# A change to a kernel

A Trainium2 kernel in raw Bass. Each change is traced through the code before it is run; then its result is given, and at the end why.

## The inputs

From the reference program:

~~~python
kernel_name = 'mk_seq_preln_d1_jaxref_r8_a874c9'
~~~

The reference program's inputs, by name, type and shape:

~~~text
L0_attn_x: float32 [4, 1024, 128]
L0_attn_Wq: float32 [128, 128]
L0_attn_bq: float32 [128]
L0_attn_Wk: float32 [128, 128]
L0_attn_bk: float32 [128]
L0_attn_Wv: float32 [128, 128]
L0_attn_bv: float32 [128]
L0_attn_Wo: float32 [128, 128]
L0_attn_bo: float32 [128]
L0_ffn_Wqkv: float32 [6, 128, 3072]
L0_ffn_q_scale: float32 [6, 64]
L0_ffn_k_scale: float32 [6, 64]
L0_ffn_Wo: float32 [6, 1024, 128]
L0_ffn_ln_g: float32 [6, 128]
L0_ffn_ln_b: float32 [6, 128]
L0_ffn_W1: float32 [6, 128, 682]
L0_ffn_b1: float32 [6, 682]
L0_ffn_W2: float32 [6, 341, 128]
L0_ffn_b2: float32 [6, 128]
~~~

## The kernel

This version passes the check below. Parts that the changes do not touch are left out, as marked.

~~~python
from contextlib import ExitStack
import numpy as np
import concourse.bass as bass
from concourse import mybir
F32 = mybir.dt.float32
F32R = mybir.dt.float32r
I32 = mybir.dt.int32
BF16 = mybir.dt.bfloat16
ACT = mybir.ActivationFunctionType
ALU = mybir.AluOpType
AX = mybir.AxisListType.X
P = 128
B, N, C = 4, 1024, 128
TPB = N // P
NT = B * TPB
# ... lines 16 to 20 left out
INNER = H * D
F = int(C * 4 * 2 / 3)
FB = [(0, 128), (128, 128), (256, F - 256)]
W1_COLS = F + FB[2][0] + P
FT = 4
NG = NT // FT
# ... lines 27 to 30 left out
RING_BANKS = 4
# ... lines 32 to 37 left out
NEWTON_OPS = 12
def rotary_constants():
    f = np.float32
    half = np.arange(0, D, 2, dtype=f)
# ... lines 42 to 46 left out
    scale = np.power(base[None], power[:, None], dtype=f)
    scale = np.concatenate([scale, scale], -1)
# ... lines 49 to 72 left out
def build(nc, consts, at, x, Wq, bq, Wk, bk, Wv, bv, Wo, bo, Wqkv, q_scale, k_scale, Wout,
          ln_g, ln_b, W1, b1, W2, b2, out):
    ctx = ExitStack()
    with ctx:
        def sb(name, shape, dt=F32):
            return ctx.enter_context(nc.sbuf_tensor(name, shape, dt))
        def sem(name):
            return ctx.enter_context(nc.semaphore(name))
        qk_ps = ctx.enter_context(nc.psum_tensor("qk_ps", [P, INNER], F32))
        s_ps = ctx.enter_context(nc.psum_tensor("s_ps", [P, 2, 512], F32))
        ring = ctx.enter_context(nc.psum_tensor("ring", [P, RING_BANKS, 512], F32))
        q_ps = qk_ps
        k_ps = ring[:, 2:4, :].rearrange("p a c -> p (a c)")
# ... lines 86 to 89 left out
        ident = const("ident")
# ... lines 91 to 93 left out
        x_tok = sb("x_tok", [P, (B * (TPB + 1) + 1) * C])
# ... lines 95 to 109 left out
        w1 = sb("w1", [P, W1_COLS])
        w2 = sb("w2", [P, 3, C])
        b1_col = sb("b1_col", [P, 2, 3])
        ln_col = sb("ln_col", [P, 2])
# ... lines 114 to 119 left out
        by_cos = sb("by_cos", [P, 2, INNER])
# ... lines 121 to 131 left out
        probs = sb("probs", [P, 2, QUADS, 2, 4, WIN])
        psum_row = sb("psum_row", [P, H])
        rrow = sb("rrow", [P, H])
# ... lines 135 to 147 stand in the diff
        late = 2 * INNER - W1_COLS - FT * P
        w1_hi, w1_lo = [parts[:, late:late + W1_COLS] for parts in (wqk_hi, wqk_lo)]
        xnT_hi, xnT_lo = [[parts[:, c:c + FT * P] for c in (late - FT * P, late + W1_COLS)]
# ... lines 151 to 156 left out
        qfT = by_cos[:, 0, :]
        kf, o0 = tiles4(by_cos[:, 1, 0:512]), tiles4(by_cos[:, 1, 512:1024])
# ... lines 159 to 162 left out
        cst_in, rotary_in, x0_in, x_in, w0_in, wqk_in, wv_in, wo_in, sc_in, w1_in, w2_in, b1_in, ln_in, b2_in = [
            sem(n) for n in ("cst_in", "rotary_in", "x0_in", "x_in", "w0_in", "wqk_in", "wv_in", "wo_in", "sc_in", "w1_in",
                             "w2_in", "b1_in", "ln_in", "b2_in")]
        out_done = sem("out_done")
        zeroed = sem("zeroed")
        consts_ready = sem("consts_ready")
        w0T_ps_ready, w0T_ready = sem("w0T_ps_ready"), sem("w0T_ready")
        x_ready = sem("x_ready")
        counts_tiles = []
        xs_in = [sem(f"xs_in{a}") for a in range(2)]
        def tile_sem(name, n=None):
            sems = [sem(name if n is None else f"{name}{i}") for i in range(n or 1)]
            counts_tiles.extend(sems)
            return sems[0] if n is None else sems
        x_mid = tile_sem("x_mid")
        norm_f, norm_h, norm_g = [
            {n: tile_sem(f"{stage}_{n}") for n in ("sums", "centred", "squared", "var", "half_var", "seed", "rsqrt")}
# ... lines 180 to 185 left out
        wvT_ps, wvT_ready, wvo_ps, wvo_ready = [sem(n) for n in ("wvT_ps", "wvT_ready", "wvo_ps", "wvo_ready")]
        tables_ready = sem("tables_ready")
        wq_hi_ready, wq_ready = sem("wq_hi_ready"), sem("wq_ready")
        xsT_ps, xsT_ready, xsT_hi_ready, xsT_lo_ready = [
            tile_sem(n) for n in ("xsT_ps", "xsT_ready", "xsT_hi_ready", "xsT_lo_ready")]
        projected, squared, summed, read, added = [
            {qk: tile_sem(f"{qk}_{n}") for qk in "qk"} for n in ("projected", "squared", "summed", "read", "added")]
        norm_step = sem("norm_step")
        k_rotated = tile_sem("k_rotated")
        qT_ps, qT_ready, kT_ps = [tile_sem(n, 2) for n in ("qT_ps", "qT_ready", "kT_ps")]
        kT_ready = {rows: tile_sem(f"kT_{rows}", 2) for rows in ("low", "high")}
        s_ready, max_done, bias_ready, exp_done, rrow_ready, p_normed = [
            tile_sem(n, 2) for n in ("s_ready", "max_done", "bias_ready", "exp_done", "rrow_ready", "p_normed")]
        pT_ps, pT_ready = [tile_sem(n, 2) for n in ("pT_ps", "pT_ready")]
# ... lines 200 to 206 stand in the diff
        final_ready = sem("final_ready")
        block = ctx.enter_context(nc.Block())
        def slot(i):
            return i + (i >> 3) + 1
        low_rows, high_rows = slice(0, D), slice(D, P)
# ... lines 212 to 219 stand in the diff
        def heads(ap, n=H):
            return ap.rearrange("p (h d) -> p h d", h=n)
        RING_USES = (("xsT", 0), ("qT0", 1), ("vo3", 2), ("vo1", 1), ("o", 3), ("vo2", 1), ("vo0", 1), ("kT0", 1),
# ... lines 223 to 227 left out
        def schedule(loop, step, depth, n, after_loop=None):
            turns = (n - depth) // 2
            for k in range(depth):
                step(k, k % 2, None)
            with loop(0, turns) as it:
                for r in range(2):
                    step(depth + r, (depth + r) % 2, it)
            k = depth + 2 * turns
            if after_loop:
# ... lines 237 to 246 stand in the diff
        def there(k, it, s, n=NT):
            return it is not None or 0 <= k - s < n
        def projection_banks(qk, k, s):
            return s_ps[:, :, :].rearrange("p a c -> p (a c)") if k == s and qk == "k" else qk_ps[:, :]
        def front_group(k, it, s):
            return k - s if it is None else 2 * it + (k - s)
        def done(T):
            return passed(T + 1)
        def passed(n):
            return n + CREDIT
        def ahead(engine, value):
            engine.compute_val(value)
            return value
        @block.tensor
        def _(pe):
            mm = nc.tensor.matmul
# ... lines 263 to 283 left out
            def step(k, par, it):
                def numerators(s):
# ... lines 286 to 290 left out
                    for t in range(FT):
                        bank = q_ps[:, 512:1024] if t < 2 else s_ps[:, 1, :]
# ... lines 293 to 296 left out
                def transposed(s):
                    if not there(k, it, s, NG):
                        return
                    G = front_group(k, it, s)
                    pe.wait_ge(f_xnT, done(G - 1))
                    pe.wait_ge(f_xn, done(G))
                    for t in range(FT):
                        last = nc.tensor.transpose(ring[:, 0, t * P:(t + 1) * P], xn4[:, t, :], ident)
                    last.then_inc(f_xnT_ps, 1)
# ... lines 306 to 356 left out
            with pe.Fori(0, DEPTH) as l:
                pe.wait_ge(x_ready, NT * l + NT)
                pe.wait_ge(wvo_ready, WVO_ROUNDS * l + WVO_ROUNDS)
                pe.wait_ge(wq_ready, 2 * l + 2)
                def freed(use, T):
                    if use == "xsT":
                        pe.wait_ge(xsT_ready, done(T))
                        pe.wait_ge(xsT_lo_ready, done(T))
                    elif use == "o":
                        pe.wait_ge(x_mid, done(T))
                    elif use[0] == "q":
                        pe.wait_ge(qT_ready[int(use[2])], done(T))
                    elif use[0] == "k":
                        pe.wait_ge(kT_ready["low"][int(use[2])], done(T))
                        pe.wait_ge(kT_ready["high"][int(use[2])], done(T))
                    elif use[0] == "p":
                        pe.wait_ge(pT_ready[int(use[2])], done(T))
# ... lines 374 to 379 stand in the diff
                        b = ring_bank((par - s) % 2, use)
                        if last_use[b]:
                            freed(*last_use[b])
                        last_use[b] = use, T0 - s
                        return ring[:, b, :]
                    def xs_transposed(s):
                        if not there(k, None, s):
                            return
                        t, T, a = t0 - s, T0 - s, (par - s) % 2
                        r = bank("xsT", s)
                        pe.wait_ge(xs_in[a], 24 * NT * l + 48 * (t >> 1) + 48)
                        nc.tensor.transpose(r[:, 0:P], xs[:, a, :], ident).then_inc(xsT_ps, 1)
                    def project(qk, n, s):
# ... lines 393 to 397 left out
                        if k > s + 1:
                            pe.wait_ge(read["k" if qk == "q" else "q"], done(T - 1 if qk == "q" else T))
                        elif k == s + 1:
                            pe.wait_ge(read["q"], done(T - 1 if qk == "q" else T))
                        cols = slice(INNER * (qk == "k") + n * 512, INNER * (qk == "k") + (n + 1) * 512)
# ... lines 403 to 408 left out
                    def transposed(qk, half, s):
                        if not there(k, None, s):
                            return
                        T = T0 - s
                        r = bank(f"{qk}T{half}", s)
                        pe.wait_ge(k_rotated if qk == "k" else added["q"], done(T))
                        for p in range(4):
                            c = (4 * half + p) * P
                            last = nc.tensor.transpose(r[:, p * P:(p + 1) * P],
                                                       qk_rot[:, 1 if qk == "k" else 0, c:c + P], ident)
                        last.then_inc((kT_ps if qk == "k" else qT_ps)[half], 1)
# ... lines 420 to 468 left out
                    def output(s):
# ... lines 470 to 477 left out
                        for n in range(2 * QUADS):
                            quad, side = n // 2, n % 2
                            for w in range(NW):
                                at_w = (NW * a + w - 1 + side) % (2 * NW)
                                last = mm(r[WIN * w:WIN * (w + 1), 0:C], pT[:, quad, side, WIN * w:WIN * (w + 1)],
                                          vo[:, at_w, quad * C:(quad + 1) * C],
                                          start=(n == 0), stop=(n == 2 * QUADS - 1))
# ... lines 485 to 496 stand in the diff
                    project("k", 0, 0)
                    project("k", 1, 0)
                    transposed("q", 1, 1)
                    transposed("k", 1, 1)
                    scores(0, 1)
                    probs_transposed(0, 2)
# ... lines 503 to 553 stand in the diff
                pe.wait_ge(g_xnT, done(NG * l + NG - 1))
                wv_transposed(0, l + 1)
                down(NG - 2, 0)
                up(NG - 1, 1, 1)
                pe.wait_ge(wvT_ready, 2 * l + 3)
                wv_transposed(1, l + 1)
                up(NG - 1, 1, 2)
                wvo_product(0, l + 1)
                down(NG - 1, 1, 0, FT // 2)
                wvo_product(1, l + 1)
                down(NG - 1, 1, FT // 2, FT)
# ... lines 565 to 567 left out
        def _(dve):
            v = nc.vector
            def rsqrt(y, src, t, h, first, steps, base):
# ... lines 571 to 582 left out
                def op(i):
                    if i:
                        dve.wait_ge(steps, base + i)
                    ops[i]().then_inc(steps, 1)
# ... lines 587 to 589 left out
            def centred(src, dst, sums, n, norm):
                v.tensor_reduce(sums, src, AX, ALU.add).then_inc(norm["sums"], 1)
                dve.wait_ge(norm["sums"], done(n))
                v.scalar_tensor_tensor(dst, wide(sums), -1.0 / C, src, ALU.mult, ALU.add).then_inc(norm["centred"], 1)
            def deviation(squares, half_var, y, n, norm):
                dve.wait_ge(norm["squared"], done(n))
                v.tensor_reduce(half_var, squares, AX, ALU.add).then_inc(norm["var"], 1)
                dve.wait_ge(norm["var"], done(n))
                v.tensor_scalar(half_var, half_var, 0.5 / C, 0.5 * EPS, ALU.mult, ALU.add).then_inc(norm["half_var"], 1)
                dve.wait_ge(norm["half_var"], done(n))
                v.tensor_scalar(y.bitcast(I32), half_var.bitcast(I32), -0.5, RSQRT_MAGIC - 2 ** 22, ALU.mult,
                                ALU.add).then_inc(norm["seed"], 1)
            def scaled(xc, dst, y, n, norm):
                dve.wait_ge(norm["rsqrt"], passed(NEWTON_OPS * (n + 1)))
                return v.tensor_tensor(dst, xc, wide(y), ALU.mult)
# ... lines 605 to 617 left out
            def step(k, par, it):
# ... lines 619 to 695 left out
                def x_normalised(s):
# ... lines 697 to 700 left out
                    scaled(x_centred, xn4[:, :, :], ln_rs[:, 0, 2, :], G, norm_f).then_inc(f_xn, 1)
                def stack_input(s):
# ... lines 703 to 705 left out
                    scaled(x1_centred, x_cols(G * FT, FT), ln_rs[:, 1, 2, :], G, norm_h).then_inc(x_ready, FT)
# ... lines 707 to 716 left out
                stack_input(5)
            schedule(dve.Fori, step, 6, n=NG)
# ... lines 719 to 740 stand in the diff
                        return v.tensor_copy(out_, in_)
                    def k_evacuated(which, half, s):
                        if not there(k, None, s):
                            return
                        t, T, a = t0 - s, T0 - s, (par - s) % 2
                        rows, n = (low_rows, 0) if which == "low" else (high_rows, 1)
                        off = P * a
                        dve.wait_ge(s_ready[half], done(T - 1))
                        dve.wait_ge(kT_ps[half], done(T))
                        copy(kT[rows, 4 * half:4 * half + 4, n, off:off + P],
                             ring[rows, ring_bank(a, f"kT{half}"), :].rearrange("p (n t) -> p n t", n=4)
                             ).then_inc(kT_ready[which][half], 1)
                    def vo_evacuated(w, s):
# ... lines 754 to 758 left out
                        copy(vo[:, NW * a + w, :], ring[:, ring_bank(a, f"vo{w}"), :]).then_inc(vo_ready[w], 1)
                    def xsT_lower(s):
# ... lines 761 to 764 left out
                        v.tensor_tensor(xsT_lo[:, a, :], ring[:, ring_bank(a, "xsT"), 0:P], xsT_hi[:, a, :].bitcast(F32),
                                        ALU.subtract).then_inc(xsT_lo_ready, 1)
                    def row_reciprocals(half, s):
                        if not there(k, None, s):
                            return
                        T, h = T0 - s, slice(8 * half, 8 * half + 8)
                        dve.wait_ge(p_normed[half], done(T - 1))
                        dve.wait_ge(exp_done[half], done(T))
                        v.reciprocal(rrow[:, h], psum_row[:, h]).then_inc(rrow_ready[half], 1)
# ... lines 774 to 800 left out
                    def inverse_norms(i0, i1, s):
# ... lines 802 to 807 left out
                        if i0 <= 1 < i1:
                            dve.wait_ge(k_rotated, done(T - 2))
                            for half in range(2):
                                dve.wait_ge(exp_done[half], done(T - 2))
# ... lines 812 to 823 left out
                    def softmax_bias(half, s):
# ... lines 825 to 827 left out
                        dve.wait_ge(exp_done[half], done(T - 1))
                        dve.wait_ge(norm_step, RSQRT_OPS * T + RSQRT_OPS)
                        dve.wait_ge(max_done[half], done(T))
                        v.scalar_tensor_tensor(nbias[:, h], smax[:, h], -1.0, rnorm[:, a, h], ALU.mult,
                                               ALU.mult).then_inc(bias_ready[half], 1)
                    def residual(s):
                        if not there(k, None, s):
                            return
                        t, T, a = t0 - s, T0 - s, (par - s) % 2
                        x_old = x_tok[:, bass.ds(ahead(dve, slot(t) * C), C)]
                        dve.wait_ge(o_ps, done(T))
                        v.tensor_tensor(x_old, ring[:, ring_bank(a, "o"), 0:C], x_old, ALU.add).then_inc(x_mid, 1)
                    xsT_lower(0)
                    sum_of_squares("k", 1)
# ... lines 842 to 851 stand in the diff
                    rotate("q", 0, 0)
# ... lines 853 to 863 stand in the diff
                    maxima(0, 1)
                    rotate("k", 1, 0)
                    softmax_bias(0, 1)
                def lower(u, par):
                    U = NG * l + u
                    dve.wait_ge(g_xnT_hi, done(U))
                    v.tensor_tensor(xnT_lo[par], xnT[:, :], xnT_hi[par].bitcast(F32),
                                    ALU.subtract).then_inc(g_xnT_lo, 1)
                def hidden(u, par, i):
                    U = NG * l + u
                    c, n = FB[i]
                    dve.wait_ge(g_down, done(U - 1 if i else U - 2))
                    dve.wait_ge(g_up, passed(6 * U + 2 * i + 2))
                    dve.wait_ge(g_gelu, passed(3 * U + i + 1))
                    v.scalar_tensor_tensor((hid[:, i, :] if i else hid_first[par])[0:n, :], up_banks[i][0][0:n, :], b1_col[0:n, 0, i:i + 1],
                                           gate[0:n, i, :], ALU.add, ALU.mult).then_inc(g_hid, 1)
                def x_new(u):
                    U = NG * l + u
                    tiles = x_cols(u * FT, FT)
                    dve.wait_ge(g_xb, done(U))
                    dve.wait_ge(g_down, done(U))
                    v.tensor_tensor(tiles, ring[:, 1, :].rearrange("p (t c) -> p t c", t=FT),
                                    xb[:, :, :], ALU.add).then_inc(x_ready, FT)
                def step4(u, par, ahead1, ahead2, ahead3):
                    hidden(u, par, 1)
                    hidden(u, par, 2)
                    if ahead2:
# ... lines 891 to 914 stand in the diff
                tiles = x_keep[:, b * TPB:(b + 1) * TPB, :]
                v.tensor_tensor(tiles, tiles, x_cols(b * TPB, TPB), ALU.add).then_inc(final_ready, 1)
        @block.scalar
        def _(act):
# ... lines 919 to 921 left out
            copy(w0T[:, :, :].rearrange("p a c -> p (a c)"), ring[:, 0, :]).then_inc(w0T_ready, 1)
            def wvT_evacuated(half, layer):
                act.wait_ge(wvT_ps, 2 * layer + half + 1)
                copy(wvT[:, 4 * half:4 * half + 4, :].rearrange("p a c -> p (a c)"),
                     ring[:, 0, :]).then_inc(wvT_ready, 1)
            def wvo_evacuated(r, layer):
                act.wait_ge(wvo_ps, WVO_ROUNDS * layer + r + 1)
                copy(wvo[:, :, r, :], ring[:, wvo_banks[r], :].rearrange("p (a c) -> p a c", a=4)).then_inc(wvo_ready, 1)
            def wqk_upper(layer, part):
                cols = slice(late, 2 * INNER) if part else slice(0, late)
                act.wait_ge(wqk_in, 16 * layer + 16)
                copy(wqk_hi[:, cols], wqk[:, cols]).then_inc(wq_hi_ready, 1)
            act.wait_ge(w0_in, 128)
            nc.scalar.activation(bq_minus[:, :], bq_col[:, :], ACT.Copy, scale=-1.0)
            def step(k, par, it):
                def normalised_evacuated(s):
# ... lines 938 to 942 left out
                    copy(xnT[:, :], ring[:, 0, :]).then_inc(f_xnT, 1)
                def squared(src, dst, norm, s):
# ... lines 945 to 994 left out
            with act.Fori(0, DEPTH) as l:
                def step(k):
# ... lines 997 to 1006 left out
                    def k_evacuated(which, half, s):
# ... lines 1008 to 1011 left out
                        off = P * a
# ... lines 1013 to 1053 left out
                    def exponentials(h0, s):
# ... lines 1055 to 1061 left out
                        for h in (h0, h0 + 1):
                            c = h % 8 * 2 * WIN
                            last = nc.scalar.activation(
                                probs[:, a, h // 4, :, h % 4, :],
                                s_ps[:, half, c:c + 2 * WIN].rearrange("p (s c) -> p s c", s=2), ACT.Exp,
                                scale=rnorm[:, a, h:h + 1], bias=nbias[:, h:h + 1],
                                accum_out=psum_row[:, h:h + 1])
                        if h0 % 8 == 6:
                            last.then_inc(exp_done[half], 1)
# ... lines 1071 to 1085 left out
                    vo_evacuated(0, 1)
                    square("k", 0)
                    k_evacuated("low", 1, 1)
# ... lines 1089 to 1105 stand in the diff
                    copy(xnT_hi[par], xnT[:, :]).then_inc(g_xnT_hi, 1)
                def gelu(u, i):
                    U = NG * l + u
                    c, n = FB[i]
                    act.wait_ge(g_hid, passed(3 * U + i - 2))
                    act.wait_ge(g_up, passed(6 * U + 2 * i + 1))
                    nc.scalar.activation(gate[0:n, i, :], up_banks[i][1][0:n, :], ACT.Gelu,
                                         bias=b1_col[0:n, 1, i:i + 1]).then_inc(g_gelu, 1)
                def w1_upper():
# ... lines 1115 to 1128 stand in the diff
                    gelu(u, 2)
                    gelu(u + 1, 0)
                    if ahead3:
                        squared4(u + 3, 1 - par)
# ... lines 1133 to 1142 stand in the diff
                wqk_upper(l + 1, 0)
                gelu(NG - 1, 1)
                wvT_evacuated(1, l + 1)
                gelu(NG - 1, 2)
                wvo_evacuated(0, l + 1)
                act.wait_ge(g_up, passed(6 * (NG * l + NG)))
# ... lines 1149 to 1151 left out
        @block.gpsimd
        def _(pool):
            g = nc.gpsimd
            g.memset(x_tok[:, :], 0.0).then_inc(zeroed, 1)
            g.memset(vo[:, 2 * NW - 1, :], 0.0).then_inc(zeroed, 1)
            def newton(rs, three_halves=three_halves[:, :]):
                _, half_var, y, t, _ = (rs[:, i, :] for i in range(5))
                ops = [
                    lambda: g.tensor_tensor(t, y, y, ALU.mult),
                    lambda: g.tensor_tensor(t, t, half_var, ALU.mult),
                    lambda: g.tensor_tensor(t, three_halves, t, ALU.subtract),
                    lambda: g.tensor_tensor(y, y, t, ALU.mult),
                ] * 3
                assert len(ops) == NEWTON_OPS
                return ops
            def inverse_deviations(*norms):
                for i in range(NEWTON_OPS):
                    for rs, n, norm in norms:
                        if i == 0:
                            pool.wait_ge(norm["seed"], done(n))
                        else:
                            pool.wait_ge(norm["rsqrt"], passed(NEWTON_OPS * n + i))
                        newton(rs)[i]().then_inc(norm["rsqrt"], 1)
            def step(k, par, it):
                def x_and_bias(s):
                    if not there(k, it, s, NG):
                        return
                    G = front_group(k, it, s)
                    pool.wait_ge(f_x1, done(G - 1))
                    g.tensor_tensor(xb[:, :, :], x_keep[:, bass.ds(G * FT, FT), :],
                                    bo_row[:, :].unsqueeze(1).broadcast_to([P, FT, C]), ALU.add).then_inc(f_xb, 1)
# ... lines 1183 to 1196 left out
            def wqk_lower(layer, part):
                cols = slice(late, 2 * INNER) if part else slice(0, late)
# ... lines 1199 to 1209 left out
            with pool.Fori(0, DEPTH) as l:
                def step(k):
# ... lines 1212 to 1222 left out
                    def add_rotated(qk, s):
# ... lines 1224 to 1228 left out
                        pool.wait_ge(read[qk], done(T))
                        g.tensor_tensor(qk_rot[:, n, :], by_cos[:, n, :], by_sin[:, n, :], ALU.add).then_inc(added[qk], 1)
                    def normalise_k(s):
# ... lines 1232 to 1237 left out
                        g.tensor_tensor(kk, kk, rnorm[:, a, H:2 * H].unsqueeze(2).broadcast_to([P, H, D]),
                                        ALU.mult).then_inc(k_rotated, 1)
                    add_rotated("q", 0)
                    add_rotated("k", 0)
# ... lines 1242 to 1270 stand in the diff
                tables(l + 1)
                x_and_bias(NG - 2)
                x_and_bias(NG - 1)
                for part in range(2):
                    wqk_lower(l + 1, part)
        @block.sync
        def _(sp):
            def load(dst, src, done):
                sp.dma_start(dst, src).then_inc(done, 16)
# ... lines 1280 to 1294 left out
            for s in counts_tiles:
                sp.sem_inc(s, CREDIT)
# ... lines 1297 to 1299 left out
            sp.wait_ge(zeroed, 4)
# ... lines 1301 to 1314 left out
            def attention_tokens(l, t, a, written=None):
                here, previous = x_cols(t), x_tok[:, bass.ds((slot(t) - 1) * C, C)]
                lo, hi = slice(0, C // 2), slice(C // 2, C)
                before = ahead(sp, done(NT * l + t - 2))
                if written is not None:
                    written = ahead(sp, written)
                    sp.wait_ge(x_ready, written)
                sp.wait_ge(xsT_ps, before)
                load(xs[:, a, lo], here[:, lo], xs_in[a])
                load(xs[1:P, a, hi], here[0:P - 1, hi], xs_in[a])
                load(xs[0:1, a, hi], previous[P - 1:P, hi], xs_in[a])
            for a in range(2):
                attention_tokens(0, a, a, FT)
            with sp.Fori(0, DEPTH) as l:
                layer = bass.ds(l, 1)
                sp.wait_ge(x_ready, NT * l + NT)
                load(w1[:, 0:2 * F], W1[layer, :, :].rearrange("l c n -> (l c) n"), w1_in)
                wd = W2[layer, :, :].rearrange("l n c -> (l n) c")
                load(w2[:, 0:2, :], wd[0:2 * P, :].rearrange("(i p) c -> p i c", p=P), w2_in)
                load(w2[0:F - 2 * P, 2, :], wd[2 * P:F, :], w2_in)
                bias = b1[layer, :].rearrange("l n -> (l n)")
                for j in range(2):
                    for i, (c, n) in enumerate(FB):
                        load(b1_col[0:n, j, i:i + 1], col(bias[j * F + c:j * F + c + n]), b1_in)
                load(ln_col[:, 0:1], col(ln_g[layer, :].rearrange("l n -> (l n)")), ln_in)
                load(ln_col[:, 1:2], col(ln_b[layer, :].rearrange("l n -> (l n)")), ln_in)
                load(b2_row[:, :], row(b2[layer, :].rearrange("l n -> (l n)")), b2_in)
                after = (l + 1) % DEPTH
                sp.wait_ge(tables_ready, l + 1)
                scales(after)
# ... lines 1345 to 1374 stand in the diff
                sp.wait_ge(xs_in[a], 24 * NT * DEPTH + 48)
            for b in range(B):
                sp.wait_ge(final_ready, b + 1)
                sp.dma_start(out[b].rearrange("(t p) c -> p t c", p=P),
                             x_keep[:, b * TPB:(b + 1) * TPB, :]).then_inc(out_done, 16)
            sp.wait_ge(out_done, 16 * B)
# ... lines 1381 to 1397 left out
~~~

## The check

Each version is built for the chip and then run in the instruction-level simulator with its race detector on. The run must end, and the outputs must be finite and agree with the reference within bounds. A version can fail by a data race, a semaphore race, a deadlock, NaN or inf, wrong values, a read of memory that it has not written, or a refusal by the build. The simulator fills memory that was never written with NaN and refuses most reads of bytes that still belong to an earlier tile.

## Change 1, to the kernel above

~~~diff
--- before.py
+++ after.py
@@ -135,13 +135,15 @@
         pT = sb("pT", [P, QUADS, 2, P])
         vo = sb("vo", [P, 2 * NW, QUADS * C])
         xn4 = sb("xn4", [P, FT, C])
+        xs4_first = sb("xs4_first", [P, 2, FT * C])
         ln_rs = sb("ln_rs", [P, 2, 5, FT])
         three_halves = sb("three_halves", [P, FT])
         xnT = sb("xnT", [P, FT * P])
         xb = sb("xb", [P, FT, C])
         gate = by_sin[:, :, :].rearrange("p a n -> p (a n)")[:, 0:3 * FT * P].rearrange("p (a n) -> p a n", a=3)
         hid = sb("hid", [P, 3, FT * P])
-        xs4_pair = by_cos[:, :, 0:FT * C].rearrange("p a (t c) -> p a t c", t=FT)
+        xs4_late = by_cos[:, :, :].rearrange("p a (b n) -> p (a b) n", b=2)
+        xs4 = [(xs4_first[:, i, :] if i < 2 else xs4_late[:, i - 2, :]).rearrange("p (t c) -> p t c", t=FT) for i in range(6)]
         squares4 = squares[:, 0:FT * C].rearrange("p (t c) -> p t c", t=FT)
         hid_first = [hid[:, 0, :], squares[:, FT * C:2 * FT * C]]
         probs_flat = probs[:, :, :, :, :, :].rearrange("p a b c d e -> p (a b c d e)")
@@ -200,7 +202,7 @@
         vo_ps, vo_ready = [tile_sem(n, NW) for n in ("vo_ps", "vo_ready")]
         o_ps = tile_sem("o_ps")
         w1_hi_ready, w1_ready = sem("w1_hi_ready"), sem("w1_ready")
-        g_xs = [sem(f"g_xs{par}") for par in range(2)]
+        g_xs = [sem(f"g_xs{i}") for i in range(6)]
         g_xn, g_xnT_ps, g_xnT, g_xnT_hi, g_xnT_lo, g_xb = [
             tile_sem(n) for n in ("g_xn", "g_xnT_ps", "g_xnT", "g_xnT_hi", "g_xnT_lo", "g_xb")]
         g_up, g_gelu, g_hid, g_down = [tile_sem(n) for n in ("g_up", "g_gelu", "g_hid", "g_down")]
@@ -212,8 +214,10 @@
         def x_cols(i, tiles=1, lo=0, n=C):
             view = x_tok[:, bass.ds((slot(i)) * C, tiles * C)]
             return view.rearrange("p (t c) -> p t c", c=C)[:, :, lo:lo + n] if tiles > 1 or n < C else view
-        up_banks = [(q_ps[:, 0:512], q_ps[:, 512:1024]), (k_ps[:, 0:512], k_ps[:, 512:1024]),
-                    (s_ps[:, 0, :], s_ps[:, 1, :])]
+        up_banks = [(q_ps[:, 0:512], q_ps[:, 512:1024]), (s_ps[:, 0, :], s_ps[:, 1, :]),
+                    (k_ps[:, 0:512], k_ps[:, 512:1024])]
+        def xs4_buffer(u):
+            return u % 6
         wvo_banks = (0, 0, 2, 3)
         def halves(ap):
             return ap.rearrange("p (h x j) -> p h x j", h=H, x=2)
@@ -237,10 +241,10 @@
                 after_loop(k)
             for k in range(k, n + depth):
                 step(k, k % 2, None)
-        def every_tile(step, depth, before_last=None):
+        def every_tile(step, depth, before={}):
             for k in range(NT + depth):
-                if before_last and k == NT + depth - 1:
-                    before_last()
+                if k in before:
+                    before[k]()
                 step(k)
         def tile_numbers(l, k):
             return k, NT * l + k
@@ -374,6 +378,44 @@
                     else:
                         pe.wait_ge(vo_ready[int(use[2])], done(T))
                 last_use = [None] * RING_BANKS
+                def transpose4(u):
+                    U = NG * l + u
+                    pe.wait_ge(g_xnT, done(U - 1))
+                    pe.wait_ge(g_xn, done(U))
+                    for t in range(FT):
+                        last = nc.tensor.transpose(ring[:, 1 if u < 2 else 0, t * P:(t + 1) * P], xn4[:, t, :], ident)
+                    last.then_inc(g_xnT_ps, 1)
+                def up(u, par, i):
+                    U = NG * l + u
+                    pe.wait_ge(g_hid, passed(3 * U + i - 2))
+                    if u == 0 and i == 0:
+                        pe.wait_ge(read["k"], done(NT * l + NT - 1))
+                        pe.wait_ge(w1_ready, l + 1)
+                    if u == 0 and i == 1:
+                        for half in range(2):
+                            pe.wait_ge(exp_done[half], done(NT * l + NT - 1))
+                    if i == 0:
+                        pe.wait_ge(g_xnT_hi, done(U))
+                        pe.wait_ge(g_xnT_lo, done(U))
+                    c, n = FB[i]
+                    for j, off in ((1, F + c), (0, c)):
+                        cols, bank = slice(off, off + P), up_banks[i][j]
+                        mm(bank, w1_hi[:, cols], xnT_hi[par], start=True, stop=False)
+                        mm(bank, w1_hi[:, cols], xnT_lo[par], start=False, stop=False)
+                        mm(bank, w1_lo[:, cols], xnT_hi[par], start=False, stop=True).then_inc(g_up, 1)
+                def down(u, par, t0=0, t1=FT):
+                    U = NG * l + u
+                    if t0 == 0:
+                        pe.wait_ge(w2_in, 32 * l + 32)
+                        pe.wait_ge(x_ready, FT * U + NT)
+                        pe.wait_ge(g_hid, passed(3 * U + 3))
+                    for t in range(t0, t1):
+                        for i in range(3):
+                            block = hid[:, i, :] if i else hid_first[par]
+                            last = mm(ring[:, 1, t * C:(t + 1) * C], block[:, t * P:(t + 1) * P], w2[:, i, :],
+                                      start=(i == 0), stop=(i == 2))
+                    if t1 == FT:
+                        last.then_inc(g_down, 1)
                 def step(k):
                     (t0, T0), par = tile_numbers(l, k), k % 2
                     def bank(use, s):
@@ -485,12 +527,20 @@
                         last.then_inc(o_ps, 1)
                     xs_transposed(0)
                     transposed("q", 0, 1)
+                    if k == NT + 1:
+                        freed(*last_use[1])
+                        transpose4(0)
                     scores(1, 2)
                     values(3, 2)
                     project("q", 0, 0)
                     project("q", 1, 0)
                     values(1, 1)
+                    if k == NT + 2:
+                        up(0, 0, 1)
                     output(3)
+                    if k == NT + 1:
+                        up(0, 0, 0)
+                        transpose4(1)
                     values(2, 1)
                     values(0, 1)
                     transposed("k", 0, 1)
@@ -503,51 +553,19 @@
                     probs_transposed(1, 2)
                 every_tile(step, 3)
                 pe.wait_ge(x_mid, done(NT * l + NT - 1))
-                pe.wait_ge(w1_ready, l + 1)
-                pe.wait_ge(w2_in, 32 * l + 32)
-                def transpose4(u):
-                    U = NG * l + u
-                    pe.wait_ge(g_xnT, done(U - 1))
-                    pe.wait_ge(g_xn, done(U))
-                    for t in range(FT):
-                        last = nc.tensor.transpose(ring[:, 0, t * P:(t + 1) * P], xn4[:, t, :], ident)
-                    last.then_inc(g_xnT_ps, 1)
-                def up(u, par, i):
-                    U = NG * l + u
-                    pe.wait_ge(g_hid, passed(3 * U + i - 2))
-                    if i == 0:
-                        pe.wait_ge(g_xnT_hi, done(U))
-                        pe.wait_ge(g_xnT_lo, done(U))
-                    c, n = FB[i]
-                    for j, off in ((1, F + c), (0, c)):
-                        cols, bank = slice(off, off + P), up_banks[i][j]
-                        mm(bank, w1_hi[:, cols], xnT_hi[par], start=True, stop=False)
-                        mm(bank, w1_hi[:, cols], xnT_lo[par], start=False, stop=False)
-                        mm(bank, w1_lo[:, cols], xnT_hi[par], start=False, stop=True).then_inc(g_up, 1)
-                def down(u, par, t0=0, t1=FT):
-                    U = NG * l + u
-                    if t0 == 0:
-                        pe.wait_ge(x_ready, FT * U + NT)
-                        pe.wait_ge(g_hid, passed(3 * U + 3))
-                    for t in range(t0, t1):
-                        for i in range(3):
-                            block = hid[:, i, :] if i else hid_first[par]
-                            last = mm(ring[:, 1, t * C:(t + 1) * C], block[:, t * P:(t + 1) * P], w2[:, i, :],
-                                      start=(i == 0), stop=(i == 2))
-                    if t1 == FT:
-                        last.then_inc(g_down, 1)
-                transpose4(0)
-                transpose4(1)
-                up(0, 0, 0)
-                with pe.Fori(0, (NG - 2) // 2) as it:
-                    for par in range(2):
-                        u = 2 * it + par
-                        up(u, par, 1)
-                        up(u, par, 2)
-                        up(u + 1, 1 - par, 0)
-                        down(u, par, 0, FT // 2)
-                        transpose4(u + 2)
-                        down(u, par, FT // 2, FT)
+                up(0, 0, 2)
+                up(1, 1, 0)
+                down(0, 0, 0, FT // 2)
+                transpose4(2)
+                down(0, 0, FT // 2, FT)
+                for u in range(1, NG - 2):
+                    par = u % 2
+                    up(u, par, 1)
+                    up(u, par, 2)
+                    up(u + 1, 1 - par, 0)
+                    down(u, par, 0, FT // 2)
+                    transpose4(u + 2)
+                    down(u, par, FT // 2, FT)
                 up(NG - 2, 0, 1)
                 up(NG - 2, 0, 2)
                 up(NG - 1, 1, 0)
@@ -719,22 +737,24 @@
             with dve.Fori(0, DEPTH) as l:
                 dve.wait_ge(tables_ready, l + 1)
                 def centre(u, par):
-                    x4 = xs4_pair[:, par]
-                    dve.wait_ge(g_xs[par], 24 * NG * l + 48 * (u >> 1) + 48)
-                    centred(x4, x4, ln_rs[:, par, 0, :], NG * l + u, norm_g)
-                def squared_early(u):
+                    b = xs4_buffer(u)
+                    dve.wait_ge(g_xs[b], 48 * (l * (2 if b < NG - 6 else 1) + u // 6) + 48)
+                    centred(xs4[b], xs4[b], ln_rs[:, par, 0, :], NG * l + u, norm_g)
+                def squared_early(u, into):
                     U = NG * l + u
-                    if u:
+                    if u == 0:
+                        dve.wait_ge(g_xnT_ps, done(U - 1))
+                    else:
                         dve.wait_ge(norm_g["var"], done(U - 1))
                     dve.wait_ge(norm_g["centred"], done(U))
-                    v.tensor_tensor(squares4, xs4_pair[:, u], xs4_pair[:, u], ALU.mult).then_inc(norm_g["squared"], 1)
-                def variance4(u, par):
-                    deviation(squares4, ln_rs[:, par, 1, :], ln_rs[:, par, 2, :], NG * l + u, norm_g)
+                    v.tensor_tensor(into, xs4[xs4_buffer(u)], xs4[xs4_buffer(u)], ALU.mult).then_inc(norm_g["squared"], 1)
+                def variance4(u, par, squared4=squares4):
+                    deviation(squared4, ln_rs[:, par, 1, :], ln_rs[:, par, 2, :], NG * l + u, norm_g)
                 def normalised(u, par):
                     U = NG * l + u
                     dve.wait_ge(g_xnT_ps, done(U - 1))
-                    counted = U + 1 if isinstance(u, int) and u == 0 else U
-                    scaled(xs4_pair[:, par], xn4[:, :, :], ln_rs[:, par, 2, :], counted, norm_g).then_inc(g_xn, 1)
+                    counted = U + 1 if u == 0 else U
+                    scaled(xs4[xs4_buffer(u)], xn4[:, :, :], ln_rs[:, par, 2, :], counted, norm_g).then_inc(g_xn, 1)
                 def step(k):
                     (t0, T0), par = tile_numbers(l, k), k % 2
                     def copy(out_, in_):
@@ -842,10 +862,13 @@
                     maxima(1, 2)
                     inverse_norms(0, 1, 1)
                     softmax_bias(1, 2)
+                    if NT - 5 <= k < NT - 3:
+                        centre(k - (NT - 5), k - (NT - 5))
+                        squared_early(k - (NT - 5), xn4[:, :, :])
+                        variance4(k - (NT - 5), k - (NT - 5), xn4[:, :, :])
                     if k == NT + 1:
-                        centre(0, 0)
-                        squared_early(0)
-                        variance4(0, 0)
+                        lower(0, 0)
+                        normalised(1, 1)
                     inverse_norms(1, 6, 1)
                     row_reciprocals(0, 2)
                     inverse_norms(6, RSQRT_OPS, 1)
@@ -853,11 +876,12 @@
                     rotate("q", 1, 0)
                     vo_evacuated(2, 1)
                     residual(3)
+                    row_reciprocals(1, 2)
                     if k == NT + 1:
-                        centre(1, 1)
-                        squared_early(1)
-                        variance4(1, 1)
-                    row_reciprocals(1, 2)
+                        lower(1, 1)
+                        centre(2, 0)
+                        squared_early(2, squares4)
+                        variance4(2, 0)
                     k_evacuated("low", 0, 1)
                     sum_of_squares("q", 0)
                     rotate("k", 0, 0)
@@ -891,24 +915,17 @@
                         normalised(u + 2, par)
                     if ahead3:
                         centre(u + 3, 1 - par)
+                    if ahead1:
+                        hidden(u + 1, 1 - par, 0)
+                    if ahead3:
                         variance4(u + 3, 1 - par)
                     if ahead2:
                         lower(u + 2, par)
-                    if ahead1:
-                        hidden(u + 1, 1 - par, 0)
                     x_new(u)
-                every_tile(step, 3, before_last=lambda: normalised(0, 0))
+                every_tile(step, 3, {NT + 1: lambda: normalised(0, 0)})
                 dve.wait_ge(b1_in, 96 * l + 96)
-                normalised(1, 1)
-                lower(0, 0)
-                lower(1, 1)
-                centre(2, 0)
-                variance4(2, 0)
                 hidden(0, 0, 0)
-                with dve.Fori(0, (NG - 4) // 2) as it:
-                    for par in range(2):
-                        step4(2 * it + par, par, True, True, True)
-                for u in range(NG - 4, NG):
+                for u in range(NG):
                     step4(u, u % 2, u + 1 < NG, u + 2 < NG, u + 3 < NG)
             dve.wait_ge(x_ready, NT * (DEPTH + 1))
             for b in range(B):
@@ -1089,17 +1106,20 @@
                     q_evacuated(1, 1)
                     k_evacuated("high", 1, 1)
                     p_evacuated(0, 2)
+                    if k == NT + 1:
+                        transposed(1)
+                        upper(1, 1)
                     p_evacuated(1, 2)
                 def squared4(u, par):
                     U = NG * l + u
                     act.wait_ge(norm_g["var"], done(U - 1))
                     act.wait_ge(norm_g["centred"], done(U))
-                    nc.scalar.activation(squares4, xs4_pair[:, par], ACT.Square).then_inc(norm_g["squared"], 1)
+                    nc.scalar.activation(squares4, xs4[xs4_buffer(u)], ACT.Square).then_inc(norm_g["squared"], 1)
                 def transposed(u):
                     U = NG * l + u
                     act.wait_ge(g_xnT_lo, done(U - 1))
                     act.wait_ge(g_xnT_ps, done(U))
-                    nc.scalar.activation(xnT[:, :], ring[:, 0, :], ACT.Identity, scale=ln_col[:, 0:1],
+                    nc.scalar.activation(xnT[:, :], ring[:, 1 if u < 2 else 0, :], ACT.Identity, scale=ln_col[:, 0:1],
                                          bias=ln_col[:, 1:2]).then_inc(g_xnT, 1)
                 def upper(u, par):
                     act.wait_ge(g_xnT, done(NG * l + u))
@@ -1115,14 +1135,13 @@
                     act.wait_ge(w1_in, 16 * l + 16)
                     act.wait_ge(projected["k"], done(NT * l + NT - 1))
                     copy(w1_hi, w1[:, :]).then_inc(w1_hi_ready, 1)
-                every_tile(step, 2, before_last=w1_upper)
-                act.wait_ge(ln_in, 32 * l + 32)
+                def first_group():
+                    w1_upper()
+                    act.wait_ge(ln_in, 32 * l + 32)
+                    transposed(0)
+                    upper(0, 0)
+                every_tile(step, 2, {NT + 1: first_group})
                 act.wait_ge(b1_in, 96 * l + 96)
-                transposed(0)
-                upper(0, 0)
-                transposed(1)
-                upper(1, 1)
-                squared4(2, 0)
                 gelu(0, 0)
                 def step4(u, par, ahead2, ahead3):
                     gelu(u, 1)
@@ -1133,10 +1152,7 @@
                     if ahead2:
                         transposed(u + 2)
                         upper(u + 2, par)
-                with act.Fori(0, (NG - 4) // 2) as it:
-                    for par in range(2):
-                        step4(2 * it + par, par, True, True)
-                for u in range(NG - 4, NG - 1):
+                for u in range(NG - 1):
                     step4(u, u % 2, u + 2 < NG, u + 3 < NG)
                 wvT_evacuated(0, l + 1)
                 act.wait_ge(g_up, passed(6 * (NG * l + NG - 1)))
@@ -1242,29 +1258,30 @@
                     normalise_k(0)
                     normalise(0, 1)
                     normalise(1, 1)
-                every_tile(step, 1)
                 def group_rsqrt(u, par):
                     inverse_deviations((ln_rs[:, par], NG * l + u, norm_g))
                 def x_and_bias(u):
                     pool.wait_ge(x_ready, NT * l + FT * u + NT)
                     g.tensor_tensor(xb[:, :, :], x_cols(u * FT, FT),
                                     b2_row[:, :].unsqueeze(1).broadcast_to([P, FT, C]), ALU.add).then_inc(g_xb, 1)
-                pool.wait_ge(norm_g["seed"], done(NG * l + 1))
-                both = newton(ln_rs[:, :, :, :].rearrange("p a i t -> p i a t"),
-                              three_halves[:, :].unsqueeze(1).broadcast_to([P, 2, FT]))
-                for i, op in enumerate(both):
-                    if i:
-                        pool.wait_ge(norm_g["rsqrt"], passed(NEWTON_OPS * NG * l + 2 * i))
-                    op().then_inc(norm_g["rsqrt"], 2)
-                pool.wait_ge(w1_hi_ready, l + 1)
-                g.tensor_tensor(w1_lo, w1[:, :], w1_hi.bitcast(F32), ALU.subtract).then_inc(w1_ready, 1)
+                def first_rsqrts():
+                    pool.wait_ge(norm_g["seed"], done(NG * l + 1))
+                    both = newton(ln_rs[:, :, :, :].rearrange("p a i t -> p i a t"),
+                                  three_halves[:, :].unsqueeze(1).broadcast_to([P, 2, FT]))
+                    for i, op in enumerate(both):
+                        if i:
+                            pool.wait_ge(norm_g["rsqrt"], passed(NEWTON_OPS * NG * l + 2 * i))
+                        op().then_inc(norm_g["rsqrt"], 2)
+                def w1_lower():
+                    pool.wait_ge(w1_hi_ready, l + 1)
+                    g.tensor_tensor(w1_lo, w1[:, :], w1_hi.bitcast(F32), ALU.subtract).then_inc(w1_ready, 1)
+                every_tile(step, 1, {NT - 2: first_rsqrts, NT: w1_lower})
                 pool.wait_ge(b2_in, 16 * l + 16)
+                group_rsqrt(2, 0)
                 pool.wait_ge(x_mid, done(NT * l + NT - 1))
-                group_rsqrt(2, 0)
-                with pool.Fori(0, (NG - 4) // 2) as it:
-                    for par in range(2):
-                        x_and_bias(2 * it + par)
-                        group_rsqrt(2 * it + par + 3, 1 - par)
+                for u in range(NG - 4):
+                    x_and_bias(u)
+                    group_rsqrt(u + 3, (u + 1) % 2)
                 x_and_bias(NG - 4)
                 group_rsqrt(NG - 1, 1)
                 x_and_bias(NG - 3)
@@ -1345,30 +1362,32 @@
                 with sp.Fori(0, NT // 2 - 1) as it:
                     for a in range(2):
                         attention_tokens(l, (2 * it + 2) + a, a)
-                def ffn_tokens(u, par):
+                def ffn_tokens(u):
                     here, before = x_cols(u * FT, FT), x_tok[:, bass.ds((slot(u * FT) - 1) * C, FT * C)]
                     before = before.rearrange("p (t c) -> p t c", c=C)
-                    x4, lo, hi = xs4_pair[:, par], slice(0, C // 2), slice(C // 2, C)
+                    b, lo, hi = xs4_buffer(u), slice(0, C // 2), slice(C // 2, C)
                     tokens = ahead(sp, done(NT * l + FT * u + FT - 1))
-                    group_before_last = ahead(sp, done(NG * l + u - 2))
+                    buffer_read = ahead(sp, done(NG * l + u - (2 if u < 2 else 6)))
                     sp.wait_ge(x_mid, tokens)
-                    sp.wait_ge(g_xn, group_before_last)
-                    load(x4[:, :, lo], here[:, :, lo], g_xs[par])
-                    load(x4[1:P, :, hi], here[0:P - 1, :, hi], g_xs[par])
-                    load(x4[0:1, :, hi], before[P - 1:P, :, hi], g_xs[par])
+                    if u < 2 or u >= 6:
+                        sp.wait_ge(g_xn, buffer_read)
+                    load(xs4[b][:, :, lo], here[:, :, lo], g_xs[b])
+                    load(xs4[b][1:P, :, hi], here[0:P - 1, :, hi], g_xs[b])
+                    load(xs4[b][0:1, :, hi], before[P - 1:P, :, hi], g_xs[b])
                 last_tile = done(NT * l + NT - 1)
+                for u in range(2):
+                    ffn_tokens(u)
                 sp.wait_ge(k_rotated, last_tile)
-                for u in range(2):
-                    ffn_tokens(u, u)
+                for u in range(2, 6):
+                    ffn_tokens(u)
                 for half in range(2):
                     sp.wait_ge(qT_ps[half], last_tile)
                     sp.wait_ge(kT_ps[half], last_tile)
                 for w in range(NW):
                     sp.wait_ge(vo_ps[w], last_tile)
                 attention_weights(after)
-                with sp.Fori(0, NG // 2 - 1) as it:
-                    for par in range(2):
-                        ffn_tokens((2 * it + 2) + par, par)
+                for u in range(6, NG):
+                    ffn_tokens(u)
                 for a in range(2):
                     attention_tokens(l + 1, a, a, NT * l + NT + FT)
             for a in range(2):
~~~

### Trace

1. Hunks in order, with NT=32, FT=4, NG=8.
   - Buffers: new `xs4_first` [P,2,512] F32, 4 KiB per partition. `xs4` becomes six views, four of them over `by_cos`.
   - `g_xs` grows from 2 to 6 semaphores.
   - `up_banks` entries 1 and 2 swap (`s_ps`, ring banks 2-3). `xs4_buffer(u) = u % 6` is new.
   - `every_tile` takes a dictionary of callbacks.
   - PE: `transpose4`, `up` and `down` are defined earlier. Calls to `transpose4(0)`, `up(0,0,0)`, `transpose4(1)` at k=33 and `up(0,0,1)` at k=34 enter the tile steps. The u loop is unrolled.
   - DVE: `centre`, `squared_early` and `variance4` for u=0,1 move to steps k=27 and k=28. `normalised` and `lower` for u=0,1 go to k=33, and so does the centring of group 2. The tail is unrolled.
   - ACT: groups 0 and 1 are evacuated around k=33, from ring bank 1.
   - Pool: `first_rsqrts` before step 30, `w1_lower` before step 32, the rest unrolled.
   - SP: `ffn_tokens` uses six buffers. Groups 0,1 come before the `k_rotated` wait, 2..5 after it, 6,7 last.

2. Shapes of the six buffers. `by_cos` is [P,2,1024], and "p a (b n) -> p (a b) n" with b=2 gives [P,4,512]. Indices i-2 for i=2..5 are 0..3, and 512 = FT*C. Each view is [P,4,128]. The shapes agree.

3. Do the `g_xs` counts agree? `ffn_tokens` issues three loads of 16, so 48 per use. Buffer 0 serves u=0,6 and buffer 1 serves u=1,7; buffers 2..5 serve one group per layer. The wait is `48 * (l * (2 if b < NG - 6 else 1) + u // 6) + 48`. For l=0: u=0 waits for 48, u=6 for 96, u=2 for 48. For l=1: u=0 waits for 144, u=5 for 96. Every value is a full total of its semaphore. Group 6 is loaded only after `g_xn` reaches done(NG*l+0), which follows the centring of group 0, so two uses never share an in-flight count.

4. Can the loads of groups 2..5 overwrite rotary data in `by_cos`? `add_rotated` on Pool consumes it, `normalise_k` behind it raises `k_rotated`, and `sp.wait_ge(k_rotated, last_tile)` stands before `for u in range(2, 6)`. The load of group 6 waits for `g_xn`. For `xs4_first`, nothing else names it; its next-layer load waits for done(NG*l+u-2), which is group 6 or 7 of the previous layer. These close.

5. PE writes at k=33. `up(0,0,0)` writes `q_ps`, which is `qk_ps`. The last projection is at k=31, and `pe.wait_ge(read["k"], done(NT * l + NT - 1))` is the wait used before a reprojection. `up(0,0,1)` writes `s_ps`, and both `exp_done` semaphores for the last tile are waited on first. `up(0,0,2)` writes ring banks 2-3 after `x_mid` of tile 31. `transpose4(0)` writes bank 1 after `freed(*last_use[1])`. The remaining uses of bank 1 involve partly unprinted RING_USES, so they are not decided here.

6. The early `centre` on DVE. In step k=27 the call is `centre(0, 0)`, whose first wait for l=0 is `g_xs[0]` >= 48. Only SP's `ffn_tokens(0)` raises `g_xs[0]`. Question: can SP reach it while DVE is in step 27?

7. SP's program order. Before `ffn_tokens` is even defined, SP runs `with sp.Fori(0, NT // 2 - 1)`, 15 trips with two tiles each, t=(2*it+2)+a: first 2,3; middle (it=7) 16,17; last 30,31. Each `attention_tokens` executes `sp.wait_ge(xsT_ps, before)` with `before = done(NT*l + t - 2)`. For t=30 that is tile 28, for t=31 tile 29, so `xsT_ps` must reach 30+CREDIT at l=0. `ffn_tokens(0)` then adds waits for `x_mid` of tile 3, produced at DVE step 6, and for `g_xn` done(-2), covered by the credit. The binding condition is therefore `xsT_ps` of tile 29.

8. Who raises `xsT_ps` for tile 29? PE's `xs_transposed(0)` with T=T0-0, the first call of PE step k=29. It is called once per step, so PE must complete steps 27 and 28 first.

9. Can PE complete step 28 while DVE stands at `centre(0,0)` in step 27? The DVE order after the new block is `inverse_norms(1, 6, 1)`, `row_reciprocals(0, 2)`, `inverse_norms(6, ...)`, `rotate("q", 0, 0)`, `rotate("q", 1, 0)`, and so on. The rotation of q for tile 27 is thus behind the block.
   PE step 28 has `transposed("q", 0, 1)` with T=27, which waits for `added["q"]` done(27). Pool increments `added` in `add_rotated`, after `pool.wait_ge(read[qk], done(T))`, summing `by_cos` and `by_sin`. The rotate body is left out, but `rotate` is issued only on DVE, and this handoff is the wait that covers its products.

10. Could the unseen rotate body signal `read` without the rotation having run? The printed DVE calls for tile 27 all come after `centre`, so an increment made inside them is blocked too.
    A second chain is independent of that body. `row_reciprocals(0, 2)` in step 27 gives `rrow_ready` for tile 25. The normalised probabilities of that tile feed `probs_transposed(0, 2)` of PE step 27. The exact normalisation wait is left out, but the value is needed there.

11. Does CREDIT release any of these waits? `xsT_ps`, `added` and `read` come from `tile_sem`, receive CREDIT once through `sp.sem_inc(s, CREDIT)`, and `passed` adds the same CREDIT. The two cancel, so no tile is skipped. `g_xs` has no credit and starts at 0, so 48 needs all three loads. The Trainium skill's DMA page says only the full increment shows that the data landed, and here the loads are not even issued.

12. The cycle, correcting any idea that a slow DMA is the only issue: DVE step 27 waits for `g_xs[0]`; SP has not issued it, because it waits for `xsT_ps` of tile 29 (or of tile 28 first); PE cannot reach step 29 before `added["q"]` of tile 27; Pool waits for `read["q"]` of tile 27; that comes from DVE work queued behind the wait. VectorE's queue is strict FIFO by the Trainium skill's TensorE page, and a sequencer's wait holds its later instructions. No timing breaks this.

13. The remaining places, briefly. `first_rsqrts` before Pool step 30 waits for seeds of both groups from DVE steps 27 and 28, an ordering that would be consistent if DVE got there. `squared_early` writing `xn4` waits for `g_xnT_ps` of the previous group at u=0 and for `var` of group 0 at u=1, so `xn4` is free. ACT's `upper(0,0)` follows `w1_upper`, which waits for the last `projected["k"]`, so the `wqk` alias is safe. Every one of these lies past the stall or adds no release to it.

14. Weighing. The stall occurs in layer 0 at DVE step 27, on every schedule, before any of the new MLP accesses to banks or aliases takes place. Possible bank-1 or space matters are unproven and later or unseen. The forecast is a hang: the centring of group 0 has been moved ahead of the point where SP can issue its tokens.

Verdict before the run: it deadlocks (chance of passing: 5 in 100).

### Result

The version deadlocked.

~~~text
DeadlockException: Deadlock detected!
simulate(): machine quiescent with 20 timeline(s) still parked — deadlock:
  core 0 I-11913: parked on SemWait { wait: SyncWait { sync_type: semaphore, id: 191, ant_name: Some("kT_ps0"), wait_mode: sem_ge_reg, wait_value: None, wait_reg: Some("Activation_tmp_11805") }, receive_overhead_ns: 8 }
  core 0 I-13687: parked on SemWait { wait: SyncWait { sync_type: semaphore, id: 185, ant_name: Some("norm_step"), wait_mode: sem_ge_reg, wait_value: None, wait_reg: Some("Pool_tmp_13684") }, receive_overhead_ns: 35 }
  core 0 I-14846: parked on SemWait { wait: SyncWait { sync_type: semaphore, id: 171, ant_name: Some("xsT_ps"), wait_mode: sem_ge_reg, wait_value: None, wait_reg: Some("SP_tmp_14456") }, receive_overhead_ns: 0 }
  core 0 I-4968: parked on SemWait { wait: SyncWait { sync_type: semaphore, id: 186, ant_name: Some("k_rotated"), wait_mode: sem_ge_reg, wait_value: None, wait_reg: Some("PE_tmp_4721") }, receive_overhead_ns: 29 }
[cut]
~~~

## Trying a fix

Steps 6 to 12 found this cycle. SP parked on `xsT_ps`, PE on `k_rotated`, Pool on `norm_step` and Activation on `kT_ps0` fit it; the DVE line is cut. Groups 0 and 1 need only `x_mid` of tiles 3 and 7, so SP must load them inside its token sequence.

~~~diff
--- before.py
+++ after.py
@@ -1360,7 +1360,4 @@
                 sp.wait_ge(tables_ready, l + 1)
                 scales(after)
-                with sp.Fori(0, NT // 2 - 1) as it:
-                    for a in range(2):
-                        attention_tokens(l, (2 * it + 2) + a, a)
                 def ffn_tokens(u):
                     here, before = x_cols(u * FT, FT), x_tok[:, bass.ds((slot(u * FT) - 1) * C, FT * C)]
@@ -1375,7 +1372,13 @@
                     load(xs4[b][1:P, :, hi], here[0:P - 1, :, hi], g_xs[b])
                     load(xs4[b][0:1, :, hi], before[P - 1:P, :, hi], g_xs[b])
-                last_tile = done(NT * l + NT - 1)
+                with sp.Fori(0, NT // 2 - 6) as it:
+                    for a in range(2):
+                        attention_tokens(l, (2 * it + 2) + a, a)
                 for u in range(2):
                     ffn_tokens(u)
+                with sp.Fori(0, 5) as it:
+                    for a in range(2):
+                        attention_tokens(l, (2 * it + NT - 10) + a, a)
+                last_tile = done(NT * l + NT - 1)
                 sp.wait_ge(k_rotated, last_tile)
                 for u in range(2, 6):
~~~

Ten trips load tiles 2 to 21, then SP loads groups 0 and 1, and five trips load tiles 22 to 31. The last wait before the groups is for `xsT_ps` of tile 19, well ahead of DVE step 27. Each semaphore keeps its count, and `xs4_first` is free from group 6 or 7 of the previous layer. The remaining risk is a fault the hang hid, likely over ring bank 1 or the whole of `by_cos`, whose other uses are partly left out. Chance of passing: 77 in 100.

The patched version passed the check.

The pass confirms that loading groups 0 and 1 between tiles 21 and 22 removes the deadlock; the patched version was not run on a chip. It cures the fault and keeps the early `centre`. In exchange, the load of tile 22 now stands behind `x_mid` of tile 7. "Groups 0 and 1 need only `x_mid`" is false: `ffn_tokens` also waits for `g_xn`, which CREDIT or the previous layer supplies.

## Why change 1 failed

Rule, from the code: on its engine, a wait cannot precede work that its own signaller depends on before it signals. Behind the wait in DVE step 27 stands `inverse_norms(1, 6, 1)` for tile 26, which `k_rotated` of that tile needs, so PE stops in step 27, likely at `transposed("k", 0, 1)`. The waits inside `normalise_k` are left out of the listing; that it waits there is inferred from Pool parked on `norm_step` and PE on `k_rotated`.

In the kernel before the change, `centre(0, 0)` stood at `k == NT + 1`, past the last token load of that layer's tiles.

A chip would hang too (not run): the Trainium skill's hang page names unsatisfiable semaphore waits as a cause.

The trace in hindsight. The trace's forecast was right. Steps 6 to 9 decided it: SP's program order against the early `centre`. PE stops one step earlier than the chain followed in step 9: at `k_rotated` of tile 26, through `inverse_norms(1, 6, 1)`, which step 9 listed but did not follow. Step 12 is therefore false in "Pool waits for `read["q"]` of tile 27": the message shows Pool parked on `norm_step`, before it gets to tile 27. Step 6 is loose in "Only SP's `ffn_tokens(0)` raises `g_xs[0]`": by step 3 group 6 raises it too, but later in SP's order. Step 10 is false in "The printed DVE calls for tile 27 all come after `centre`": `xsT_lower(0)` in step 27 serves tile 27 and precedes it. Steps 9 and 10 also lean on the left-out rotate and probability bodies. The first result leaves bank 1 open; the patched version keeps those lines and passes.

To carry over. When a consumer's wait is moved earlier in a software-pipelined loop, check in the signalling engine's program order that its increment is issued before any wait that needs work queued behind the moved wait.
